# Rescheduling the first phase: deferred and paired K/V projections, reordered early loads, and Q projection issued in half-size groups

A Trainium2 kernel in raw Bass for eight cores, reviewed for correctness before it was run.

## The reference

~~~python
import numpy as np
import jax
import jax.numpy as jnp
def _softmax(x, axis=-1):
    return jax.nn.softmax(x, axis=axis)
def _gelu(x):
    return jax.nn.gelu(x, approximate=True)
def _silu(x):
    return jax.nn.silu(x)
def _sigmoid(x):
    return jax.nn.sigmoid(x)
def _layernorm(x, axis=-1, eps=1e-5):
    m = jnp.mean(x, axis=axis, keepdims=True)
    v = jnp.var(x, axis=axis, keepdims=True)
    return (x - m) / jnp.sqrt(v + eps)
def _scatter_add(tgt, idx, src, axis=0):
    return tgt.at[idx].add(src)
def _segment_sum(src, seg, n):
    return jax.ops.segment_sum(src, seg, n)
kernel_name = 'mk_sandwich_d1_jaxref_4096_aedf91'
def setup_inputs(seed: int = 0):
    np.random.seed(seed)
    _w = jnp.asarray
    def _L0_attn_setup():
        import jax, jax.numpy as jnp
        import numpy as np
        H = 32
        DH = 128
        WINDOW = 512
        SCALE = 1.0 / float(np.sqrt(DH))
        ROPE_BASE = 10000.0
        def _rope_cache(S, D, base=ROPE_BASE):
            inv_freq = 1.0 / base ** (np.arange(0, D, 2, dtype=np.float32) / D)
            t = np.arange(S, dtype=np.float32)
            f = np.outer(t, inv_freq)
            cos = np.zeros((S, D), dtype=np.float32)
            sin = np.zeros((S, D), dtype=np.float32)
            cos[:, 0::2] = np.cos(f)
            cos[:, 1::2] = np.cos(f)
            sin[:, 0::2] = np.sin(f)
            sin[:, 1::2] = np.sin(f)
            return (jnp.asarray(cos), jnp.asarray(sin))
        def _rotate_half(x):
            h = x.shape[-1] // 2
            return jnp.concatenate([-x[..., h:], x[..., :h]], axis=-1)
        def _sliding_window_attn(Q, K, V, scale, window):
            B, Hh, S, D = Q.shape
            out = jnp.zeros_like(Q)
            half = window // 2
            for i in range(0, S, half):
                end = min(i + window, S)
                Qw = Q[:, :, i:end]
                Kw = K[:, i:end]
                Vw = V[:, i:end]
                scores = jnp.einsum('bhqd,bkd->bhqk', Qw, Kw) * scale
                attn = jax.nn.sigmoid(scores)
                attn = attn / jnp.sum(attn, axis=-1, keepdims=True)
                wout = jnp.einsum('bhqk,bkd->bhqd', attn, Vw)
                if i == 0:
                    out = out.at[:, :, i:end].set(wout)
                else:
                    oe = min(i + half, S)
                    alpha = jnp.linspace(0.0, 1.0, oe - i, dtype=Q.dtype).reshape(1, 1, -1, 1)
                    blended = (1.0 - alpha) * out[:, :, i:oe] + alpha * wout[:, :, :oe - i]
                    out = out.at[:, :, i:oe].set(blended)
                    if oe < end:
                        out = out.at[:, :, oe:end].set(wout[:, :, oe - i:])
            return out
        key = jax.random.key(seed)
        k0, k1, k2, k3, k4 = jax.random.split(key, 5)
        B, S, HD = (8, 1024, 4096)
        x = jax.random.normal(k0, (B, S, HD), dtype=jnp.float32)
        Wq = jax.random.normal(k1, (HD, HD), dtype=jnp.float32) * 0.02
        Wk = jax.random.normal(k2, (DH, HD), dtype=jnp.float32) * 0.02
        Wv = jax.random.normal(k3, (DH, HD), dtype=jnp.float32) * 0.02
        Wo = jax.random.normal(k4, (HD, HD), dtype=jnp.float32) * 0.02
        return {'x': x, 'Wq': Wq, 'Wk': Wk, 'Wv': Wv, 'Wo': Wo}
    _L0_attn_in = _L0_attn_setup()
    def _L0_ffn_setup():
        import jax, jax.numpy as jnp
        import numpy as np
        R = 16
        ALPHA = 32
        SCALING = ALPHA / R
        E = 8
        TOP_K = 2
        key = jax.random.key(seed)
        ks = jax.random.split(key, 5)
        B, S, D = (4, 2048, 4096)
        x = jax.random.normal(ks[0], (B, S, D), dtype=jnp.float32)
        base_W = jax.random.normal(ks[1], (D, D), dtype=jnp.float32) * 0.02
        router_W = jax.random.normal(ks[2], (E, D), dtype=jnp.float32) * 0.02
        lora_A = jax.random.normal(ks[3], (E, D, R), dtype=jnp.float32) * 0.02
        lora_B = jax.random.normal(ks[4], (E, R, D), dtype=jnp.float32) * 0.02
        return {'x': x, 'base_W': base_W, 'router_W': router_W, 'lora_A': lora_A, 'lora_B': lora_B}
    _L0_ffn_in = _L0_ffn_setup()
    _d = {
        "L0_attn_x": _L0_attn_in["x"],
        "L0_attn_Wq": _L0_attn_in["Wq"],
        "L0_attn_Wk": _L0_attn_in["Wk"],
        "L0_attn_Wv": _L0_attn_in["Wv"],
        "L0_attn_Wo": _L0_attn_in["Wo"],
        "L0_ffn_base_W": _L0_ffn_in["base_W"],
        "L0_ffn_router_W": _L0_ffn_in["router_W"],
        "L0_ffn_lora_A": _L0_ffn_in["lora_A"],
        "L0_ffn_lora_B": _L0_ffn_in["lora_B"],
    }
    _x0 = _d["L0_attn_x"]
    _d["L0_attn_x"] = jax.random.normal(jax.random.fold_in(jax.random.key(seed), 1), (2, 4096, 4096), dtype=_x0.dtype)
    del _x0
    return _d
def reference(L0_attn_x, L0_attn_Wq, L0_attn_Wk, L0_attn_Wv, L0_attn_Wo, L0_ffn_base_W, L0_ffn_router_W, L0_ffn_lora_A, L0_ffn_lora_B):
    def _L0_attn_ref(x, Wq, Wk, Wv, Wo):
        import jax, jax.numpy as jnp
        import numpy as np
        H = 32
        DH = 128
        WINDOW = 512
        SCALE = 1.0 / float(np.sqrt(DH))
        ROPE_BASE = 10000.0
        def _rope_cache(S, D, base=ROPE_BASE):
            inv_freq = 1.0 / base ** (np.arange(0, D, 2, dtype=np.float32) / D)
            t = np.arange(S, dtype=np.float32)
            f = np.outer(t, inv_freq)
            cos = np.zeros((S, D), dtype=np.float32)
            sin = np.zeros((S, D), dtype=np.float32)
            cos[:, 0::2] = np.cos(f)
            cos[:, 1::2] = np.cos(f)
            sin[:, 0::2] = np.sin(f)
            sin[:, 1::2] = np.sin(f)
            return (jnp.asarray(cos), jnp.asarray(sin))
        def _rotate_half(x):
            h = x.shape[-1] // 2
            return jnp.concatenate([-x[..., h:], x[..., :h]], axis=-1)
        def _sliding_window_attn(Q, K, V, scale, window):
            B, Hh, S, D = Q.shape
            out = jnp.zeros_like(Q)
            half = window // 2
            for i in range(0, S, half):
                end = min(i + window, S)
                Qw = Q[:, :, i:end]
                Kw = K[:, i:end]
                Vw = V[:, i:end]
                scores = jnp.einsum('bhqd,bkd->bhqk', Qw, Kw) * scale
                attn = jax.nn.sigmoid(scores)
                attn = attn / jnp.sum(attn, axis=-1, keepdims=True)
                wout = jnp.einsum('bhqk,bkd->bhqd', attn, Vw)
                if i == 0:
                    out = out.at[:, :, i:end].set(wout)
                else:
                    oe = min(i + half, S)
                    alpha = jnp.linspace(0.0, 1.0, oe - i, dtype=Q.dtype).reshape(1, 1, -1, 1)
                    blended = (1.0 - alpha) * out[:, :, i:oe] + alpha * wout[:, :, :oe - i]
                    out = out.at[:, :, i:oe].set(blended)
                    if oe < end:
                        out = out.at[:, :, oe:end].set(wout[:, :, oe - i:])
            return out
        B, S, HD = x.shape
        Q = (x @ Wq.T).reshape(B, S, H, DH).transpose(0, 2, 1, 3)
        K = x @ Wk.T
        V = x @ Wv.T
        cos, sin = _rope_cache(S, DH)
        Qr = Q * cos + _rotate_half(Q) * sin
        Kr = K * cos + _rotate_half(K) * sin
        out = _sliding_window_attn(Qr, Kr, V, SCALE, WINDOW)
        out = out.transpose(0, 2, 1, 3).reshape(B, S, HD)
        return out @ Wo.T
    def _L0_ffn_ref(x, base_W, router_W, lora_A, lora_B):
        import jax, jax.numpy as jnp
        import numpy as np
        R = 16
        ALPHA = 32
        SCALING = ALPHA / R
        E = 8
        TOP_K = 2
        base = jnp.einsum('bsd,od->bso', x, base_W)
        logits = jnp.einsum('bsd,ed->bse', x, router_W)
        probs = jax.nn.softmax(logits.astype(jnp.float32), axis=-1)
        top_vals, top_idx = jax.lax.top_k(probs, TOP_K)
        rw = top_vals / jnp.sum(top_vals, axis=-1, keepdims=True)
        w_dense = jnp.sum(jax.nn.one_hot(top_idx, E, dtype=rw.dtype) * rw[..., None], axis=-2).astype(x.dtype)
        mid = jnp.einsum('bsd,edr->bser', x, lora_A)
        mid = mid * w_dense[..., None]
        inc = jnp.einsum('bser,erd->bsd', mid, lora_B)
        return base + inc * SCALING
    x = L0_attn_x
    x = x + _layernorm(_L0_attn_ref(_layernorm(x, axis=-1), L0_attn_Wq, L0_attn_Wk, L0_attn_Wv, L0_attn_Wo), axis=-1)
    x = x + _layernorm(_L0_ffn_ref(_layernorm(x, axis=-1), L0_ffn_base_W, L0_ffn_router_W, L0_ffn_lora_A, L0_ffn_lora_B), axis=-1)
    return x
~~~

## The kernel before

This version passed the check below.

Parts that the change does not touch are left out, as marked.

~~~python
import contextlib
import numpy as np
import concourse.bass as bass
import concourse.mybir as mybir
from concourse.bass_utils import run_bass_kernel_spmd
F32 = mybir.dt.float32
BF16 = mybir.dt.bfloat16
AF = mybir.ActivationFunctionType
ALU = mybir.AluOpType
AX = mybir.AxisListType
D = 4096
DH = 128
H = 32
TOWN = 1024
TEXT = 1536
NT = 8
NTX = 12
EPS = 1e-5
SCALE = 1.0 / float(np.sqrt(DH))
NCORES = 8
WO_SLABS = [(512 * i, 512) for i in range(7)] + [(3584, 256), (3840, 256)]
BASE_SLABS = [(512 * i, 512) for i in range(6)] + [(3584, 256), (3072, 512), (3840, 256)]
def _rope_cache(S=4096, Dh=DH, base=10000.0):
# ... lines 24 to 29 left out
    sin[:, 0::2] = np.sin(f); sin[:, 1::2] = np.sin(f)
    return cos, sin
class Sem:
    __slots__ = ("h", "n", "name")
# ... lines 34 to 37 left out
ENGINES = ("sync", "gpsimd", "tensor", "vector", "scalar")
class Prog:
# ... lines 40 to 42 left out
    def sem(self, name):
        return Sem(self.nc.alloc_semaphore(name=name), name)
    def op(self, eng, fn, waits=(), inc=None, inc_by=1):
        if inc is not None:
            inc.n += inc_by
        self.ops[eng].append((fn, tuple(waits), inc, inc_by))
    def emit(self):
        block = self.nc.Block()
        with block:
            for eng_name in ENGINES:
                oplist = self.ops[eng_name]
                def make(oplist):
                    def body(eng):
                        for fn, waits, inc, inc_by in oplist:
                            for s, v in waits:
                                if v > 0:
                                    eng.wait_ge(s.h, v)
                            inst = fn(eng)
                            if inc is not None:
                                inst.then_inc(inc.h, inc_by)
                    return body
                getattr(block, eng_name)(make(oplist))
def tok(s):
    return (s, s.n)
def build_program():
    nc = bass.Bass("TRN2", target_bir_lowering=False)
    def din(name, shape, dt=F32):
        return nc.dram_tensor(name, list(shape), dt, kind="ExternalInput").ap()
# ... lines 71 to 78 left out
    kcs = din("kcs", (TEXT, 2 * DH))
    vmask = din("vmask", (128, NTX))
    alpha_in = din("alpha_in", (128, 16))
    identity = din("identity", (128, 128))
    out_hbm = nc.dram_tensor("out", [TOWN, D], F32, kind="ExternalOutput").ap()
    x1_dram = nc.dram_tensor("x1_scratch", [TOWN, D], BF16, kind="Internal").ap()
    BASE = 16384 + 64
    CONST = BASE
    R2 = BASE + 2560
    R1 = R2 + 65536
    W = R1 + 65536
    SCR = W + 65536
    def sb(name, shape, dt, off):
        return nc.alloc_sbuf_tensor_at(name, list(shape), dt, offset=off)
    identB = sb("identB", (128, 128), BF16, CONST)
    alpha_s = sb("alpha_s", (128, 16), F32, CONST + 256)
    vmask_s = sb("vmask_s", (128, NTX), F32, CONST + 320)
    urs = sb("urs", (128, 32), F32, CONST + 384)
    st = sb("st", (128, NT, 8, 6), F32, CONST + 704)
# ... lines 98 to 120 left out
    krT = sb("krT", (128, TEXT), BF16, SCR)
    v_aug = sb("v_aug", (128, NTX, 130), BF16, SCR + 3072)
    ct1 = [sb(f"ct1_{i}", (128, 128), F32, SCR + 6208 + 512 * i) for i in range(4)]
    ct2 = [sb(f"ct2_{i}", (128, 128), F32, SCR + 8256 + 512 * i) for i in range(4)]
    cbl = [sb(f"cbl_{i}", (128, 128), BF16, SCR + 10304 + 256 * i) for i in range(4)]
    QR_OFF = [W + 16384, W + 18432, W + 30720, SCR + 11328]
# ... lines 127 to 132 left out
    SLOT_OFF = [W + 49152, W + 57344, W, W + 8192, W + 16384, W + 24576, W + 32768, W + 40960]
# ... lines 134 to 144 left out
    ps_all = es.enter_context(nc.psum_tensor("ps_all", [128, 4096], F32))
    ps = [ps_all[:, 512 * i:512 * (i + 1)] for i in range(8)]
    P = Prog(nc)
# ... lines 148 to 152 left out
    s_kcs = [P.sem(f"s_kcs{i}") for i in range(4)]
    s_wkv = P.sem("s_wkv")
    s_wq = [P.sem(f"s_wq{i}") for i in range(4)]
    s_f = P.sem("s_f")
# ... lines 157 to 165 left out
    s_kev = P.sem("s_kev")
    s_q = P.sem("s_q")
    s_rm = P.sem("s_rmul")
    s_rp = P.sem("s_rp")
# ... lines 170 to 177 left out
    s_ae = P.sem("s_ae")
    P.op("gpsimd", lambda e: e.dma_start(out=identB[:, :], in_=identity[:, :]), inc=s_id, inc_by=16)
    ID_READY = tok(s_id)
    P.op("scalar", lambda e: e.dma_start(out=vmask_s[:, :], in_=vmask[:, :]), inc=s_vm, inc_by=16)
    VM_READY = tok(s_vm)
    P.op("scalar", lambda e: e.dma_start(out=alpha_s[:, :], in_=alpha_in[:, :]), inc=s_c, inc_by=16)
    C_READY = tok(s_c)
    def use_table(func):
        P.op("scalar", lambda e: e.activation(out=small[:, 60:72], in_=vmask_s[:, :], func=func),
             waits=[VM_READY])
    ORDER = [2, 3, 4, 5, 6, 7, 8, 9, 0, 1, 10, 11]
    xap_tok, t1_tok, krp_tok, x_half = {}, {}, {}, {}
    def load_x(i):
        buf, ext = i % 3, ORDER[i]
        x_half[i] = []
        for k in range(2):
            P.op("sync", lambda e, k=k: e.dma_start(
                    out=xst[buf][:, 2048 * k:2048 * (k + 1)],
                    in_=x_ext[ext * 128:(ext + 1) * 128, 2048 * k:2048 * (k + 1)]),
                 waits=([xap_tok[i - 3]] if i >= 3 and k == 0 else []), inc=s_x[buf][k], inc_by=16)
            x_half[i].append(tok(s_x[buf][k]))
    kcs_tok = {}
    def load_kcs(i):
        buf, ext = i % 4, ORDER[i]
        P.op("sync", lambda e: e.dma_start(out=kcs_s[buf][:, :], in_=kcs[ext * 128:(ext + 1) * 128, :]),
             waits=([krp_tok[i - 4]] if i >= 4 else []), inc=s_kcs[buf], inc_by=16)
        kcs_tok[i] = tok(s_kcs[buf])
    ln1_in = {}
    def ln1_stats(i):
        buf, q = i % 3, i & 1
        for k in range(8):
            P.op("vector", lambda e, k=k: e.bn_stats(st[:, q, k, :], xst[buf][:, 512 * k:512 * (k + 1)]),
                 waits=([x_half[i][k // 4]] if k % 4 == 0 else []), inc=(s_f if k == 7 else None))
        P.op("vector", lambda e: e.bn_aggr(mv[q], st[:, q, :, :]),
             waits=[tok(s_f)] + ([xap_tok[i - 2]] if i >= 2 else []), inc=s_f)
        P.op("vector", lambda e: e.tensor_scalar(lnv[q], mv[q][:, 1:2], EPS, None, ALU.add),
             waits=[tok(s_f)], inc=s_f)
        P.op("vector", lambda e: e.tensor_scalar(mv[q][:, 0:1], mv[q][:, 0:1], -1.0, None, ALU.mult), inc=s_f)
        ln1_in[i] = tok(s_f)
    def ln1_apply(i):
# ... lines 218 to 222 left out
        P.op("scalar", lambda e: e.activation(out=negmr[q], in_=mv[q][:, 0:1], func=AF.Copy, scale=rstd[q]),
             waits=[tok(s_fa)], inc=s_fa)
        P.op("scalar", lambda e: e.activation(out=xn[q][:, :], in_=xst[buf][:, :], func=AF.Identity,
                                              scale=rstd[q], bias=negmr[q]),
             waits=[tok(s_fa)] + t1_tok.get(i - 2, []), inc=s_xap)
        xap_tok[i] = tok(s_xap)
    def ln1_view(i):
        ext = ORDER[i]
        if 2 <= ext < 10:
            return lambda d0, d1: ln1T[:, d0:d1, (ext - 2) * 128:(ext - 1) * 128]
        return lambda d0, d1: halo[i & 1][:, d0:d1, :]
    T1_BANK = [0, 1, 7]
    t1_free = [[], [], []]
    ev_tok, kv_tok = {}, {}
    def ln1_tr(i, g):
        q, bk = i & 1, g % 3
        pb = ps[T1_BANK[bk]].bitcast(BF16)
        for k in range(8):
            dt = 8 * g + k
            P.op("tensor", lambda e, k=k, dt=dt: e.transpose(
                    pb[:, k * 128:(k + 1) * 128], xn[q][:, dt * 128:(dt + 1) * 128], identB[:, :]),
                 waits=([xap_tok[i], ID_READY] + t1_free[bk]) if k == 0 else [],
                 inc=(s_t1 if k == 7 else None))
        t1_tok[i] = [tok(s_t1)]
        src = pb.rearrange("p (a b) -> p a b", a=8)
        dst = ln1_view(i)(8 * g, 8 * g + 8)
        halo_free = [kv_tok[i - 2]] if ORDER[i] in (10, 11) and g == 0 else []
        if g < 3:
            P.op("scalar", lambda e: e.activation(out=dst, in_=src, func=AF.Copy),
                 waits=[tok(s_t1)] + halo_free, inc=s_t1a)
            t1_free[bk] = [tok(s_t1a)]
            ev_tok.setdefault(i, []).append(tok(s_t1a))
    def ln1_ev3(i):
        pb = ps[T1_BANK[0]].bitcast(BF16)
        src = pb.rearrange("p (a b) -> p a b", a=8)
        dst = ln1_view(i)(24, 32)
        halo_free = [kv_tok[i - 2]] if ORDER[i] in (10, 11) else []
        P.op("vector", lambda e: e.tensor_copy(dst, src), waits=t1_tok[i] + halo_free, inc=s_t1v)
        t1_free[0] = [tok(s_t1v)]
        ev_tok[i].append(tok(s_t1v))
    kvb_free = [[], []]
    def kv_mm(i, d0, d1):
        bk = i & 1
        view = ln1_view(i)
        for d in range(d0, d1):
            P.op("tensor", lambda e, d=d: e.matmul(
                    ps[2 + bk][:, 0:256], view(d, d + 1), wkv_s[:, d, :], start=(d == 0), stop=(d == 31)),
                 waits=([WKV_READY] + ev_tok[i] + kvb_free[bk]) if d == 0 else [],
                 inc=(s_kv if d == 31 else None))
        if d1 == 32:
            kv_tok[i] = tok(s_kv)
    ktp_tok = {}
    def k_rope(i):
        bk, ext = i & 1, ORDER[i]
        kb = ps[2 + bk]
        cs = kcs_s[i % 4]
        P.op("vector", lambda e: e.tensor_mul(km1[bk][:, :], kb[:, 0:128], cs[:, 0:128]),
             waits=[kv_tok[i], kcs_tok[i]] + ktp_tok.get(i - 2, []))
        P.op("vector", lambda e: e.tensor_mul(km2[bk][:, 0:64], kb[:, 64:128], cs[:, 128:192]))
        P.op("vector", lambda e: e.tensor_mul(km2[bk][:, 64:128], kb[:, 0:64], cs[:, 192:256]), inc=s_krp)
        krp_tok[i] = tok(s_krp)
        P.op("vector", lambda e: e.tensor_copy(v_aug[:, ext, 1:129], kb[:, 128:256]), inc=s_vcp)
        kvb_free[bk] = [tok(s_vcp)]
    def k_tr(i):
        bk, ext = i & 1, ORDER[i]
        P.op("tensor", lambda e: e.matmul(ps[6][:, 0:128], km1[bk][:, :], identB[:, :], start=True, stop=False),
             waits=[krp_tok[i], tok(s_kev)])
        P.op("tensor", lambda e: e.matmul(ps[6][:, 0:128], km2[bk][:, :], identB[:, :], start=False, stop=True),
             inc=s_ktp)
        ktp_tok[i] = [tok(s_ktp)]
        P.op("scalar", lambda e: e.activation(out=krT[:, ext * 128:(ext + 1) * 128], in_=ps[6][:, 0:128],
                                              func=AF.Copy),
             waits=[tok(s_ktp)], inc=s_kev)
    wq_val, wq_done = {}, {}
    def wq_slot(h):
        return [2, 3, 2, 3][h] if h < 4 else [0, 1, 2, 3][(h - 4) % 4]
    def load_wq(h, waits):
        sl = wq_slot(h)
        P.op("gpsimd", lambda e: e.dma_start(out=wslot[sl][:, :], in_=wqp[h, :, :]),
             waits=waits, inc=s_wq[sl], inc_by=16)
        wq_val[h] = tok(s_wq[sl])
    qb_free = [[], []]
    s_tok, rp_tok = {}, {}
    Q_JOBS = [(0, 0), (1, 0), (0, 1), (1, 1)] + [(h, hf) for h in range(2, H) for hf in range(2)]
    def q_group(n):
        j, g = n // 4, n % 4
        h, hf = Q_JOBS[j]
        bk = j & 1
        reg = ps[4 + bk][:, :]
        wt = wslot[wq_slot(h)]
        for d in range(8 * g, 8 * g + 8):
            ws = []
            if g == 0 and d == 0:
                ws = qb_free[bk] + [wq_val[h]]
                if h == 0:
                    ws = ws + [x for i in range(4 * hf, 4 * hf + 4) for x in ev_tok[i]]
            P.op("tensor", lambda e, d=d: e.matmul(
                    reg, wt[:, d * 128:(d + 1) * 128], ln1T[:, d, 512 * hf:512 * (hf + 1)],
                    start=(d == 0), stop=(d == 31)),
                 waits=ws, inc=(s_q if d == 31 else None))
        if g == 3 and hf == 1:
            wq_done[h] = tok(s_q)
        return (h, hf, bk, tok(s_q)) if g == 3 else None
    def q_rope(job):
        h, hf, bk, ready = job
        reg = ps[4 + bk]
        cols = slice(512 * hf, 512 * (hf + 1))
        P.op("vector", lambda e: e.tensor_mul(qm1[:, :], reg, cosT_s[:, cols]),
             waits=[ready, CS_READY, tok(s_rp)])
        P.op("vector", lambda e: e.tensor_mul(qm2[0:64, :], reg[64:128, :], sinS_s[64:128, cols]))
        P.op("vector", lambda e: e.tensor_mul(qm2[64:128, :], reg[0:64, :], sinS_s[0:64, cols]),
             inc=s_rm)
        qb_free[bk] = [tok(s_rm)]
        P.op("vector", lambda e: e.tensor_add(qrT[h % 4][:, cols], qm1[:, :], qm2[:, :]),
             waits=[tok(s_rm)] + ([s_tok[4 * (h - 4) + 2 * hf + 1]] if h >= 4 else []), inc=s_rp)
        rp_tok[(h, hf)] = tok(s_rp)
    pending = []
    q_pos = [0]
    wq_late = []
    def q_next():
        if q_pos[0] >= 4 * len(Q_JOBS):
            return
        job = q_group(q_pos[0])
        q_pos[0] += 1
        if job is not None:
            pending.append(job)
            h = job[0]
            if job[1] == 1:
                nxt = h + 2 if h < 2 else h + 4
                if nxt in (6, 7):
                    wq_late.append(nxt)
                elif nxt < H:
                    load_wq(nxt, [wq_done[h]])
                else:
                    slot_free[nxt - H] = [wq_done[h]]
                    load_piece(nxt - H)
    def ropes():
        while pending:
            q_rope(pending.pop(0))
    use_table(AF.Exp)
    load_x(0)
    for h4 in range(2):
        P.op("gpsimd", lambda e, h4=h4: e.dma_start(
                out=wkv_s[:, 16 * h4:16 * (h4 + 1), :],
                in_=wkv[:, 4096 * h4:4096 * (h4 + 1)].rearrange("p (d c) -> p d c", d=16)),
             waits=([x_half[0][1]] if h4 == 0 else []), inc=s_wkv, inc_by=16)
    WKV_READY = tok(s_wkv)
    P.op("gpsimd", lambda e: e.dma_start(out=cosT_s[:, :], in_=cosT[:, :]), inc=s_cs, inc_by=16)
    P.op("gpsimd", lambda e: e.dma_start(out=sinS_s[:, :], in_=sinS[:, :]), inc=s_cs, inc_by=16)
    CS_READY = tok(s_cs)
    load_kcs(0)
    load_x(1)
    load_kcs(1)
    load_x(2)
    load_kcs(2)
    load_kcs(3)
    def start_stage(i):
        if i >= 1 and i - 1 < NTX:
            for g in range(3):
                ln1_tr(i - 1, g)
        if i >= 2:
            kv_mm(i - 2, 0, 32)
        if i >= 1 and i - 1 < NTX:
            ln1_tr(i - 1, 3)
            ln1_ev3(i - 1)
        if i >= 2:
            k_rope(i - 2)
            if i + 2 < NTX:
                load_kcs(i + 2)
        if i + 1 < NTX:
            ln1_stats(i + 1)
        if i < NTX:
            ln1_apply(i)
            if i + 3 < NTX:
                load_x(i + 3)
        if i == 1:
            load_wq(0, [x_half[2][1]])
        if i == 4:
            load_wq(1, [x_half[5][1]])
        if i == NTX:
            load_wq(4, t1_tok[NTX - 1])
            load_wq(5, t1_tok[NTX - 1])
    ln1_stats(0)
    Q_AHEAD = 32
    for i in range(NTX + 2):
        start_stage(i)
        if i >= 3 and i - 3 < NTX:
            k_tr(i - 3)
        if i == NTX:
            use_table(AF.Sigmoid)
        if i >= 4:
            for _ in range(2 if i < 8 else 4):
                if q_pos[0] < Q_AHEAD:
                    q_next()
            ropes()
    for h in wq_late:
        load_wq(h, [wq_done[h - 4]])
    k_tr(NTX - 1)
    while q_pos[0] < Q_AHEAD:
        q_next()
    ropes()
    KR_READY = tok(s_kev)
    KV_DONE = tok(s_kv)
    V_READY = tok(s_vcp)
    for col in (0, 129):
        P.op("vector", lambda e, col=col: e.tensor_copy(v_aug[:, :, col], vmask_s[:, :]),
             waits=[VM_READY], inc=s_vcp)
    V1_READY = tok(s_vcp)
    T1_DONE = t1_tok[NTX - 1] + ev_tok[NTX - 1]
    sg_free = [[], [], []]
    ps_sc_free = [list(T1_DONE) + kvb_free[0] + kvb_free[1]]
    av_free = [[KR_READY], [KR_READY]]
    at_free = [[V_READY]]
    cbl_free = [[], [], [], []]
    sg_tok, av_tok, cc_tok, ae_tok = {}, {}, {}, {}
    def scores(k):
        h, c = k // 4, k % 4
        for j in range(6):
            ws = []
            if j == 0:
                ws = ps_sc_free[0] + [rp_tok[(h, c // 2)]] + ([KR_READY] if k == 0 else [])
            P.op("tensor", lambda e, j=j: e.matmul(
                    ps[j // 2][:, (j % 2) * 256:(j % 2) * 256 + 256],
                    krT[:, 256 * c + 128 * j:256 * c + 128 * j + 128],
                    qrT[h % 4][:, 256 * c:256 * c + 256], start=True, stop=True),
                 waits=ws, inc=(s_sc if j == 5 else None))
        s_tok[k] = tok(s_sc)
    def sigmoid(k):
        b = k % 3
        P.op("scalar", lambda e: e.activation(out=sig[b][:, :], in_=ps_all[:, 0:1536], func=AF.Sigmoid,
                                              scale=SCALE),
             waits=[s_tok[k]] + sg_free[b] + ([KV_DONE] if k == 0 else []), inc=s_sg)
        ps_sc_free[0] = [tok(s_sg)]
        sg_tok[k] = tok(s_sg)
    def attn_v(k):
        c, b = k % 4, k % 3
        for qh in range(2):
            for j in range(6):
                o0, o1, v0, v1 = [(0, 129, 1, 130), (128, 258, 0, 130), (257, 386, 0, 129)][j // 2]
                ws = []
                if j == 0:
                    ws = av_free[qh] + ([sg_tok[k]] if qh == 0 else []) + ([V1_READY] if k == 0 else [])
                P.op("tensor", lambda e, j=j, qh=qh, o0=o0, o1=o1, v0=v0, v1=v1: e.matmul(
                        ps[6 + qh][:, o0:o1],
                        sig[b][:, j * 256 + qh * 128:j * 256 + qh * 128 + 128],
                        v_aug[:, 2 * c + j, v0:v1], start=(j == 0), stop=(j == 5),
                        skip_group_check=True),
                     waits=ws, inc=(s_av if j == 5 else None))
        av_tok[k] = tok(s_av)
        sg_free[b] = [tok(s_av)]
    av2 = ps_all[:, 3072:4096].rearrange("p (b c) -> p b c", b=2)
    def combine(k):
        c, q = k % 4, k & 1
        o = 16 * q
        ur = urs[:, o:o + 4].rearrange("p (b c) -> p b c", b=2)
        uu = urs[:, o + 4:o + 8].rearrange("p (b c) -> p b c", b=2)
        P.op("vector", lambda e: e.reciprocal(ur, av2[:, :, 128:258:129]), waits=[av_tok[k]], inc=s_u)
        P.op("vector", lambda e: e.tensor_mul(uu, ur, alpha_s[:, 4 * c:4 * c + 4].rearrange(
                "p (b c) -> p b c", b=2)), waits=[tok(s_u), C_READY], inc=s_u)
        u_ready = tok(s_u)
        P.op("vector", lambda e: e.tensor_add(urs[:, o + 8:o + 10], uu[:, :, 0], uu[:, :, 1]),
             waits=[u_ready], inc=s_u)
        u2_ready = tok(s_u)
        for qh in range(2):
            i = 2 * q + qh
            P.op("scalar", lambda e, i=i, qh=qh: e.activation(
                    out=ct1[i][:, :], in_=ps[6 + qh][:, 0:128], func=AF.Copy,
                    scale=urs[:, o + 4 + 2 * qh:o + 5 + 2 * qh]),
                 waits=[u_ready], inc=s_ca)
            ca = tok(s_ca)
            P.op("vector", lambda e, i=i, qh=qh: e.scalar_tensor_tensor(
                    ct2[i][:, :], ps[6 + qh][:, 129:257], urs[:, o + 8 + qh:o + 9 + qh], ct1[i][:, :],
                    ALU.mult, ALU.add),
                 waits=[ca, u2_ready], inc=s_cb)
            P.op("vector", lambda e, i=i, qh=qh: e.scalar_tensor_tensor(
                    cbl[i][:, :], ps[6 + qh][:, 258:386], urs[:, o + 5 + 2 * qh:o + 6 + 2 * qh], ct2[i][:, :],
                    ALU.mult, ALU.add),
# ... lines 500 to 503 left out
    def attn_tr(k):
        h, c, q = k // 4, k % 4, k & 1
        for qh in range(2):
            P.op("tensor", lambda e, qh=qh: e.transpose(
                    at_pb[:, qh * 128:(qh + 1) * 128], cbl[2 * q + qh][:, :], identB[:, :]),
                 waits=([cc_tok[k]] + at_free[0]) if qh == 0 else [], inc=(s_at if qh == 1 else None))
        cbl_free[2 * q] = [tok(s_at)]
        cbl_free[2 * q + 1] = [tok(s_at)]
# ... lines 512 to 516 left out
    def slab_pieces(widths, first_piece):
        out, i = [], first_piece
        for c0, w in widths:
# ... lines 520 to 524 left out
            out.append(lst)
        return out
    WO_P = slab_pieces(WO_SLABS, 0)
    BA_P = slab_pieces(BASE_SLABS, 32)
# ... lines 529 to 556 left out
    slot_free = [[] for _ in range(8)]
    def load_piece(i, extra=()):
        sl = i % 8
        P.op("gpsimd", lambda e: e.dma_start(out=wslot[sl][:, :], in_=wall[i, :, :]),
             waits=list(slot_free[sl]) + list(extra), inc=s_w[sl], inc_by=16)
        w_val[i] = tok(s_w[sl])
    rid_free = [[], []]
    rid_val = {}
    def load_rider(s):
        par = s & 1
        c0, w = BASE_SLABS[s]
        P.op("gpsimd", lambda e: e.dma_start(out=rid[par][:, 0:w], in_=b_all[:, c0:c0 + w]),
             waits=rid_free[par], inc=s_rid[par], inc_by=16)
        rid_val[s] = tok(s_rid[par])
    bank_free = [[] for _ in range(8)]
    bank_i = [0]
    def take_bank():
        b = bank_i[0] % 4
        bank_i[0] += 1
        return b
    def proj_mms(reg, lhsT, t, pieces, d0, d1, first_waits, is_last_tile, is_first_tile,
                 close):
        for d in range(d0, d1):
            i, lo, ndt, w = [q for q in pieces if q[1] <= d < q[1] + q[2]][0]
            rhs = wslot[i % 8][:, (d - lo) * w:(d - lo + 1) * w]
            ws = list(first_waits) if d == d0 else []
            if is_first_tile and d == lo:
                ws.append(w_val[i])
            end = close and d == 31
            rel = is_last_tile and d == lo + ndt - 1
            inc = s_grp if end else (s_wrel if rel else None)
            P.op("tensor", lambda e, rhs=rhs, d=d: e.matmul(
                    reg, lhsT[:, d, t * 128:(t + 1) * 128], rhs,
                    start=(d == 0), stop=(end and d == 31)),
                 waits=ws, inc=inc)
            if rel and inc is not None:
                slot_free[i % 8] = [tok(inc)]
    def evac_group(b, w, dst):
        reg = ps[b][:, 0:w]
        P.op("scalar", lambda e: e.activation(out=dst, in_=reg, func=AF.Copy),
             waits=[tok(s_grp)], inc=s_gev)
        bank_free[b] = [tok(s_gev)]
        return tok(s_gev)
    stats_in = {}
    def emit_stats(t, k, src, waits):
        P.op("vector", lambda e: e.bn_stats(st[:, t, k, :], src), waits=waits, inc=s_lnd)
        stats_in[t] = tok(s_lnd)
    def wo_group(s, t):
        c0, w = WO_SLABS[s]
        if s == 0 and t < 2:
            b, d0 = 4 + t, FILL_D
        else:
            b, d0 = take_bank(), 0
        proj_mms(ps[b][:, 0:w], attn_T, t, WO_P[s], d0, 32, bank_free[b] + ([ATTN_READY] if s == 0 else []),
                 t == NT - 1, t == 0, True)
        ev = evac_group(b, w, proj[:, t, c0:c0 + w])
        if s < 7:
            emit_stats(t, s, proj[:, t, c0:c0 + w], [ev])
        return ev
    def ln_head(t, waits, q):
        P.op("vector", lambda e: e.bn_aggr(mv[q][:, :], st[:, t, :, :]), waits=list(waits), inc=s_lnd)
        P.op("vector", lambda e: e.tensor_scalar(lnv[q][:, :], mv[q][:, 1:2], EPS, None, ALU.add),
             waits=[tok(s_lnd)], inc=s_lnd)
        P.op("scalar", lambda e: e.activation(out=lnv[q][:, :], in_=lnv[q][:, :], func=AF.Ln),
             waits=[tok(s_lnd)], inc=s_lna)
        P.op("scalar", lambda e: e.activation(out=rstd[q][:, :], in_=lnv[q][:, :], func=AF.Exp, scale=-0.5),
             waits=[tok(s_lna)], inc=s_lna)
        return tok(s_lna)
    def ln_shift(q, rs):
        P.op("vector", lambda e: e.tensor_scalar(negmr[q][:, :], mv[q][:, 0:1], rstd[q][:, :], -1.0,
                                                 ALU.mult, ALU.mult),
             waits=[rs], inc=s_lnd)
        return tok(s_lnd)
    NSTEP = 4 * H
    FILL_D = 30
    fill = [(t, d) for lo, hi in ((0, 24), (24, FILL_D)) for t in range(2) for d in range(lo, hi)]
    for k in range(NSTEP + 2):
        if k < NSTEP:
            scores(k)
        if k >= 2:
            combine(k - 2)
        if k < NSTEP:
            sigmoid(k)
        ropes()
        if k < NSTEP:
            while q_pos[0] < min(4 * len(Q_JOBS), Q_AHEAD + (224 * (k + 1) + 124) // 125):
                q_next()
        if k >= 125:
            for t, d in fill[12 * (k - 125):12 * (k - 124)]:
                proj_mms(ps[4 + t][:, 0:512], attn_T, t, WO_P[0], d, d + 1,
                         (qb_free[t] + [ae_tok[4 * FILL_D - 1]]) if d == 0 else [], False, t == 0, False)
        if 1 <= k <= NSTEP:
            attn_v(k - 1)
        if k >= 2:
            attn_tr(k - 2)
    ATTN_READY = tok(s_ae)
    PS_FREE = [ATTN_READY]
    SCR_FREE = [ATTN_READY]
    for sl in (4, 5):
        slot_free[sl] = [tok(s_rp), s_tok[NSTEP - 1]]
    for sl in (6, 7):
        slot_free[sl] = [av_tok[NSTEP - 1]]
    for b in range(4):
        bank_free[b] = list(PS_FREE)
    for i in range(4, 8):
        load_piece(i)
    P.op("gpsimd", lambda e: e.dma_start(out=ar_s[:, :, :], in_=ar_all.rearrange("p (d c) -> p d c", d=32)),
         waits=SCR_FREE, inc=s_ar, inc_by=16)
    AR_READY = tok(s_ar)
    load_rider(0)
    load_rider(1)
    for s in range(7):
        for t in range(NT):
            wo_group(s, t)
        for i, _, _, _ in (BA_P[0] if s == 6 else WO_P[7] + WO_P[8] if s == 5 else WO_P[s + 2]):
            load_piece(i)
    for t in range(NT):
        wo_group(7, t)
    xr_free = [list(slot_free[4]), list(slot_free[5])]
    xr_val = {}
    def load_xr(t):
        par = t & 1
        P.op("gpsimd", lambda e: e.dma_start(out=xr[par][:, :], in_=x_ext[(t + 2) * 128:(t + 3) * 128, :]),
             waits=xr_free[par], inc=s_xr[par], inc_by=16)
        xr_val[t] = tok(s_xr[par])
    last_ev = {}
    rs_a, rs_c, x1_tok, sp_tok, xn_tok, t2_tok, mg_tok = {}, {}, {}, {}, {}, {}, {}
    def w_last(t):
        last_ev[t] = wo_group(8, t)
    def st_a(t):
        emit_stats(t, 7, proj[:, t, 3584:4096], [last_ev[t]])
        rs_a[t] = ln_head(t, [stats_in[t]], 0)
    def st_b(t):
        nm = ln_shift(0, rs_a[t])
        P.op("vector", lambda e: e.tensor_scalar(proj[:, t, :], proj[:, t, :], rstd[0][:, :], negmr[0][:, :],
                                                 ALU.mult, ALU.add),
             waits=[nm], inc=s_n1)
        par = t & 1
        P.op("vector", lambda e: e.tensor_add(proj[:, t, :], proj[:, t, :], xr[par][:, :]),
             waits=[tok(s_n1), xr_val[t]], inc=s_x1)
        x1_tok[t] = tok(s_x1)
        xr_free[par] = [x1_tok[t]]
        P.op("sync", lambda e: e.dma_start(out=x1_dram[t * 128:(t + 1) * 128, :], in_=proj[:, t, :]),
             waits=[x1_tok[t]], inc=s_sp[par], inc_by=16)
        sp_tok[t] = tok(s_sp[par])
    def st_c(t):
        for k in range(8):
            emit_stats(t, k, proj[:, t, 512 * k:512 * (k + 1)], [x1_tok[t]] if k == 0 else [])
        rs_c[t] = ln_head(t, [stats_in[t]], 1)
    def st_d(t):
        nm = ln_shift(1, rs_c[t])
        P.op("vector", lambda e: e.tensor_scalar(proj[:, t, :], proj[:, t, :], rstd[1][:, :], negmr[1][:, :],
                                                 ALU.mult, ALU.add),
             waits=[nm, sp_tok[t]], inc=s_xn)
        xn_tok[t] = tok(s_xn)
    t2_free = [list(bank_free[4]), list(bank_free[5])]
    def tr_group(t, g):
        bk = g & 1
        pb = ps[4 + bk].bitcast(BF16)
        for k in range(8):
            dt = 8 * g + k
            P.op("tensor", lambda e, k=k, dt=dt: e.transpose(
                    pb[:, k * 128:(k + 1) * 128], proj[:, t, dt * 128:(dt + 1) * 128], identB[:, :]),
                 waits=([xn_tok[t]] + t2_free[bk]) if k == 0 else [],
                 inc=(s_t2 if k == 7 else None))
        P.op("scalar", lambda e: e.activation(
                out=ln2T[:, 8 * g:8 * g + 8, t * 128:(t + 1) * 128],
                in_=pb.rearrange("p (a b) -> p a b", a=8), func=AF.Copy),
             waits=[tok(s_t2)], inc=s_t2e)
        t2_free[bk] = [tok(s_t2e)]
        t2_tok[t] = tok(s_t2e)
    rbank_free = [list(PS_FREE)]
    rsb_free = [[]]
    def router_mm(t):
        for d in range(32):
            P.op("tensor", lambda e, d=d: e.matmul(
                    ps[6][:, 0:136], ln2T[:, d, t * 128:(t + 1) * 128], ar_s[:, d, :],
                    start=(d == 0), stop=(d == 31)),
                 waits=([t2_tok[t], AR_READY] + rbank_free[0]) if d == 0 else [],
                 inc=(s_rm if d == 31 else None))
        P.op("scalar", lambda e: e.activation(out=rsb[:, :], in_=ps[6][:, 0:136], func=AF.Copy),
             waits=[tok(s_rm)] + rsb_free[0], inc=s_rme)
        rbank_free[0] = [tok(s_rme)]
    def router_chain(t):
        lg = rsb[:, 128:136]
        P.op("vector", lambda e: e.max(mx8[:, :], lg), waits=[tok(s_rme)], inc=s_rch)
        P.op("vector", lambda e: e.tensor_scalar(dlog[:, :], lg, mx8[:, 0:1], None, ALU.subtract),
             waits=[tok(s_rch)], inc=s_rch)
        P.op("scalar", lambda e: e.activation(out=edl[:, :], in_=dlog[:, :], func=AF.Exp),
# ... lines 746 to 769 left out
    def base_close(s, t, b, extra):
# ... lines 771 to 775 left out
        if t == NT - 1:
            rid_free[par] = [tok(s_grp)]
        return evac_group(b, w, proj[:, t, c0:c0 + w])
    def base_group(s, t):
        b = take_bank()
        proj_mms(ps[b][:, 0:BASE_SLABS[s][1]], ln2T, t, BA_P[s], 0, 32, bank_free[b] + [t2_tok[t]],
                 t == NT - 1, t == 0, False)
        return base_close(s, t, b, [])
    def w_split(t):
        b = take_bank()
# ... lines 786 to 790 left out
        def done():
            last_ev[t] = evac_group(b, w, proj[:, t, c0:c0 + w])
        return part, done
    LEAD = 4
    load_xr(0)
# ... lines 796 to 855 left out
    def load_x1(t, c):
        i = 4 * (t & 1) + c
        P.op("gpsimd", lambda e: e.dma_start(
                out=x1c[i][:, :], in_=x1_dram[t * 128:(t + 1) * 128, 1024 * c:1024 * (c + 1)]),
             waits=x1_free[i] + ([sp_tok[NT - 2], sp_tok[NT - 1]] if t == 0 and c == 0 else []),
             inc=s_x1l[i], inc_by=16)
        x1_val[(t, c)] = tok(s_x1l[i])
    out_bufs = []
# ... lines 864 to 869 left out
    def fin_apply(t, c):
# ... lines 871 to 876 left out
        zq[(t, c)] = (dst, tok(s_z), o)
        if c == 3 and t < 6:
            for k in range(2):
                out_bufs.append((oprj[t][:, 1024 * k:1024 * (k + 1)], [tok(s_z)], s_ox[2 * t + k]))
    def fin_add(t, c):
# ... lines 882 to 886 left out
        P.op("sync", lambda e: e.dma_start(
                out=out_hbm[t * 128:(t + 1) * 128, c * 1024:(c + 1) * 1024], in_=dst),
             waits=[tok(s_za)], inc=o, inc_by=16)
        out_bufs.append((dst, [tok(o)], o))
        if t + 2 < NT:
# ... lines 892 to 909 left out
    for t in range(NT):
# ... lines 911 to 919 left out
        for c in range(4):
            if t == 0 and c >= 2:
                fin_add(0, c - 2)
            fin_apply(t, c)
# ... lines 924 to 927 left out
    es.close()
    return nc
def _host_inputs(inputs):
    x = np.asarray(inputs["L0_attn_x"])
# ... lines 932 to 935 left out
    def col_blocks(wt, w):
        n = wt.shape[1]
        return wt.reshape(32, 128, n // w, w).transpose(2, 1, 0, 3).reshape(n // w, 128, 32 * w)
    wqp = np.ascontiguousarray(col_blocks(Wq.T, 128))
    wkv = np.ascontiguousarray(col_blocks(np.concatenate([Wk.T, Wv.T], axis=1), 256)[0])
    woT = Wo.T
    baseT = baseW.T
    def pieces(wt, slabs):
        out = []
        for c0, w in slabs:
            ndt = 4096 // w
            for k in range(32 // ndt):
                blk = wt[k * ndt * 128:(k + 1) * ndt * 128, c0:c0 + w]
                out.append(blk.reshape(ndt, 128, w).transpose(1, 0, 2).reshape(128, 4096))
        return out
    wall = np.stack(pieces(woT, WO_SLABS) + pieces(baseT, BASE_SLABS))
    a_cols = loraA.transpose(1, 0, 2).reshape(D, 128)
# ... lines 953 to 959 left out
    for core in range(NCORES):
        b, q = core // 4, core % 4
        t0 = 1024 * q
        x_ext_a = np.zeros((TEXT, D), dtype=np.float32)
        lo = max(0, t0 - 256); hi = min(4096, t0 + 1280)
        x_ext_a[lo - (t0 - 256): hi - (t0 - 256)] = x[b, lo:hi]
        own = slice(t0, t0 + TOWN)
# ... lines 967 to 969 left out
        kcs_a[lo - (t0 - 256): hi - (t0 - 256)] = np.concatenate(
            [cos[lo:hi], -sin[lo:hi, :64], sin[lo:hi, 64:]], axis=1)
        vmask_a = np.ones((128, NTX), dtype=np.float32)
        if q == 3:
            vmask_a[:, 10:12] = 0.0
        alpha_a = np.zeros((128, 16), dtype=np.float32)
        for c in range(4):
            a = lin.copy()
            if q == 0 and c == 0:
                a = np.ones(256, dtype=np.float32)
            for qh in range(2):
# ... lines 981 to 986 left out
        })
    return in_maps
def kernel(**inputs):
    in_maps = _host_inputs(inputs)
# ... lines 991 to 993 left out
    for core in range(NCORES):
        b, q = core // 4, core % 4
        out[b, 1024 * q:1024 * (q + 1)] = res.results[core]["out"]
    return out
~~~

## The change

The change reorders the LN1, K/V and Q pipeline at the front of the kernel. The first three x tiles and the first Q weight are loaded ahead of the K/V weight. K/V projections start at stage 5 and run in pairs, through the tables `KV_AT` and `KT_AT`, until they catch up with the LN1 tiles. Q projection work is cut into groups of four matmuls instead of eight, so that it spreads more evenly over the early stages and the attention steps.

~~~diff
--- before.py
+++ after.py
@@ -304,14 +304,14 @@
     qb_free = [[], []]
     s_tok, rp_tok = {}, {}
     Q_JOBS = [(0, 0), (1, 0), (0, 1), (1, 1)] + [(h, hf) for h in range(2, H) for hf in range(2)]
     def q_group(n):
-        j, g = n // 4, n % 4
+        j, g = n // 8, n % 8
         h, hf = Q_JOBS[j]
         bk = j & 1
         reg = ps[4 + bk][:, :]
         wt = wslot[wq_slot(h)]
-        for d in range(8 * g, 8 * g + 8):
+        for d in range(4 * g, 4 * g + 4):
             ws = []
             if g == 0 and d == 0:
                 ws = qb_free[bk] + [wq_val[h]]
                 if h == 0:
@@ -319,11 +319,11 @@
             P.op("tensor", lambda e, d=d: e.matmul(
                     reg, wt[:, d * 128:(d + 1) * 128], ln1T[:, d, 512 * hf:512 * (hf + 1)],
                     start=(d == 0), stop=(d == 31)),
                  waits=ws, inc=(s_q if d == 31 else None))
-        if g == 3 and hf == 1:
+        if g == 7 and hf == 1:
             wq_done[h] = tok(s_q)
-        return (h, hf, bk, tok(s_q)) if g == 3 else None
+        return (h, hf, bk, tok(s_q)) if g == 7 else None
     def q_rope(job):
         h, hf, bk, ready = job
         reg = ps[4 + bk]
         cols = slice(512 * hf, 512 * (hf + 1))
@@ -339,9 +339,9 @@
     pending = []
     q_pos = [0]
     wq_late = []
     def q_next():
-        if q_pos[0] >= 4 * len(Q_JOBS):
+        if q_pos[0] >= 8 * len(Q_JOBS):
             return
         job = q_group(q_pos[0])
         q_pos[0] += 1
         if job is not None:
@@ -360,59 +360,62 @@
         while pending:
             q_rope(pending.pop(0))
     use_table(AF.Exp)
     load_x(0)
+    load_x(1)
+    load_x(2)
+    load_wq(0, [x_half[1][1]])
     for h4 in range(2):
         P.op("gpsimd", lambda e, h4=h4: e.dma_start(
                 out=wkv_s[:, 16 * h4:16 * (h4 + 1), :],
                 in_=wkv[:, 4096 * h4:4096 * (h4 + 1)].rearrange("p (d c) -> p d c", d=16)),
-             waits=([x_half[0][1]] if h4 == 0 else []), inc=s_wkv, inc_by=16)
+             waits=([x_half[2][1]] if h4 == 0 else []), inc=s_wkv, inc_by=16)
     WKV_READY = tok(s_wkv)
     P.op("gpsimd", lambda e: e.dma_start(out=cosT_s[:, :], in_=cosT[:, :]), inc=s_cs, inc_by=16)
     P.op("gpsimd", lambda e: e.dma_start(out=sinS_s[:, :], in_=sinS[:, :]), inc=s_cs, inc_by=16)
     CS_READY = tok(s_cs)
-    load_kcs(0)
-    load_x(1)
-    load_kcs(1)
-    load_x(2)
-    load_kcs(2)
-    load_kcs(3)
+    KV_AT = {5: [0, 1], 6: [2, 3], 7: [4, 5], 8: [6], 9: [7], 10: [8], 11: [9], 12: [10], 13: [11]}
+    KT_AT = {s + 1: KV_AT[s] for s in KV_AT}
+    Q_AT = {4: 8, 6: 4, 7: 4}
     def start_stage(i):
         if i >= 1 and i - 1 < NTX:
             for g in range(3):
                 ln1_tr(i - 1, g)
-        if i >= 2:
-            kv_mm(i - 2, 0, 32)
-        if i >= 1 and i - 1 < NTX:
+        for j in KT_AT.get(i, []):
+            k_tr(j)
+        for n, j in enumerate(KV_AT.get(i, [])):
+            kv_mm(j, 0, 32)
+            if n == 0 and i - 1 < NTX:
+                ln1_tr(i - 1, 3)
+                ln1_ev3(i - 1)
+            k_rope(j)
+            if j + 4 < NTX:
+                load_kcs(j + 4)
+        if i not in KV_AT and i >= 1:
             ln1_tr(i - 1, 3)
             ln1_ev3(i - 1)
-        if i >= 2:
-            k_rope(i - 2)
-            if i + 2 < NTX:
-                load_kcs(i + 2)
         if i + 1 < NTX:
             ln1_stats(i + 1)
         if i < NTX:
             ln1_apply(i)
             if i + 3 < NTX:
                 load_x(i + 3)
-        if i == 1:
-            load_wq(0, [x_half[2][1]])
+        if i == 2:
+            for j in range(4):
+                load_kcs(j)
         if i == 4:
-            load_wq(1, [x_half[5][1]])
+            load_wq(1, [x_half[4][1]])
         if i == NTX:
             load_wq(4, t1_tok[NTX - 1])
             load_wq(5, t1_tok[NTX - 1])
     ln1_stats(0)
-    Q_AHEAD = 32
+    Q_AHEAD = 64
     for i in range(NTX + 2):
         start_stage(i)
-        if i >= 3 and i - 3 < NTX:
-            k_tr(i - 3)
         if i == NTX:
             use_table(AF.Sigmoid)
         if i >= 4:
-            for _ in range(2 if i < 8 else 4):
+            for _ in range(Q_AT.get(i, 0) if i < 8 else 8):
                 if q_pos[0] < Q_AHEAD:
                     q_next()
             ropes()
     for h in wq_late:
@@ -638,9 +641,9 @@
         if k < NSTEP:
             sigmoid(k)
         ropes()
         if k < NSTEP:
-            while q_pos[0] < min(4 * len(Q_JOBS), Q_AHEAD + (224 * (k + 1) + 124) // 125):
+            while q_pos[0] < min(8 * len(Q_JOBS), Q_AHEAD + (448 * (k + 1) + 124) // 125):
                 q_next()
         if k >= 125:
             for t, d in fill[12 * (k - 125):12 * (k - 124)]:
                 proj_mms(ps[4 + t][:, 0:512], attn_T, t, WO_P[0], d, d + 1,
~~~

## The check

The check is the build for the chip, then a run in the instruction-level simulator with its race detector on. The run must end, and the outputs must be finite and agree with the reference within bounds. The ways it can end:

A. it passes
B. a data race: two accesses to the same memory (SBUF, PSUM or DRAM) that nothing orders, a PSUM bank conflict among them
C. a semaphore race: a wait that different increments can meet, or an increment or clear that is not ordered with a wait and can change what the wait sees
D. deadlock or hang: instructions wait on each other for ever, whether the build finds the cycle, the simulator stops, or the run times out
E. NaN or inf turns up in an output or on the way
F. wrong values: finite, but they differ from the reference by more than the check allows
G. a read of memory that was never written or still holds another tile's data, or an access out of bounds
H. the build refuses the kernel: no space, an operand or instruction that the hardware rules do not allow, or a check of the builder such as low-precision accumulation
I. the chip stops the program with an error

## The review, before the run

**Coverage.** `KV_AT` lists tiles 0 to 11 once each, over stages 5 to 13. `KT_AT` shifts each entry by one stage. Its stage 14 never runs, but tile 11 is handled by the remaining `k_tr(NTX - 1)`. `ln1_tr(i-1, 3)` and `ln1_ev3` are issued once per tile: stages 1–4 use the `i not in KV_AT` branch and stages 5–12 use `n == 0`. Stage 13 issues neither, which is right.

**K/V banks 2 and 3.** `kv_mm(j)` waits on `kvb_free[j & 1]`, which the preceding `k_rope(j-2)` has already set. Paired tiles use different banks. Safe.

**`km1`/`km2` reuse.** This is the doubtful place, because `ktp_tok.get(i - 2, [])` drops the wait silently if `k_tr` has not been emitted.
- Stage 6 emits `k_tr(0)` and `k_tr(1)` before `k_rope(2)` and `k_rope(3)`.
- Stage 7 emits `k_tr(2)` and `k_tr(3)` before ropes 4 and 5.
- Stage 8 emits `k_tr(4)` and `k_tr(5)` before rope 6. Rope 7 at stage 9 needs `ktp_tok[5]`, and later stages keep the same distance.

No token is missing. Bank 6 between back-to-back `k_tr` calls is guarded by `tok(s_kev)`.

**kcs buffers.** Loads 0–3 go out at stage 2, before the first rope at stage 5. `load_kcs(j + 4)` follows `k_rope(j)` and waits on `krp_tok[j]`. The last such load is tile 11, at stage 9.

**Deadlock on the sync queue.** `load_kcs(4)` and `load_kcs(5)` now sit ahead of `load_x(8)`. They need `krp_tok[0]` and `krp_tok[1]`, which need `kv_mm(1)`, `ln1_tr(4, 3)` and x tile 4, loaded at stage 1. At stage 6, `load_x(9)` sits behind the ropes of tiles 2 and 3, which need nothing past x tile 5 in PE order. No cycle.

**gpsimd queue.** It waits on x tiles 1, 2 and 4, all issued on sync without depending on anything on gpsimd behind the identity load. Waiting on `x_half` while later loads raise the same semaphore was already the pattern before.

**Halo reuse.** `ln1_tr(10, 0)` at stage 11 needs `kv_tok[8]`, set at stage 10. Tile 11 at stage 12 needs `kv_tok[9]`, set at stage 11.

**Q prefix.** Eight groups run at stage 4, four each at stages 6 and 7, and eight at each of stages 8–13: 8 + 4 + 4 + 48 = 64 = `Q_AHEAD`.
- Job (0,0) at stage 4 waits on `ev_tok[0..3]`; tile 3's last evacuation is emitted earlier in that stage.
- Job (0,1) at stage 8 waits on `ev_tok[4..7]`, which is likewise complete.
- Job (1,0) stays open in bank 5 over stages 6–7, and nothing else uses that bank.
- `wq_val[1]` exists from stage 4. Weights 2 and 3 wait on `wq_done`.
- `d == 31` falls in `g == 7`, so `s_q` still increments once per job.

**Q in attention.** 64 + 448 = 512 is reached at k = 124, so the last rope is at 125.
- Scores for (31,1) come at k = 126. Job (31,0) finishes at 122, its rope is at 123 and its scores are at 124. With job number m = 2h + hf, the general bound holds for m up to 63.
- At most four groups per step against eight per job means `q_rope` of job m−2 is emitted before job m opens its bank.
- `s_tok` used by `q_rope` exists: job 8 ropes at step 2 and needs step 1.
- `fill` at k ≥ 125 comes after `ropes()`, so `qb_free` is current, and pieces 0–3 have been loaded.

**Phase boundary.** `KR_READY`, `KV_DONE`, `V_READY` and `T1_DONE` are still taken after all their producers.

**Numerics, layouts.** Every matmul, operand and accumulation order within a bank is the same as before.

**Least trusted.** SBUF offsets in left-out lines could alias a buffer that is now written earlier (`wslot[2]`, `qrT[0]`). Both were already written with no release wait on an earlier owner, so the memory appears to have been free from the start.

Chances: A 91%, B 3%, C 1%, D 2%, E 0.5%, F 1%, G 0.5%, H 0.5%, I 0.5%.
Forecast: A

## The result

The version passed the check. It also gave the right result on a Trainium2 chip.

## An earlier try

An earlier version of this change failed with a data race:

~~~text
RaceCondition: Single-core race (core 0)
READ(km1_0_65) without proper synchronization with prior op WRITE(km1_0_65) which is DVE instruction #96, but this READ is only synchronized with DVE instructions through #83.
Prior Instruction I-13040 : DVE TensorTensor out=[dt.bfloat16@km1_0_65_set:[[128, 128], [1, 128]]] in=[dt.float32@ps_all_set+1024:[[4096, 128], [1, 128]], dt.float32@kcs2_63_set:[[256, 128], [1, 128]]] op=AluOpType.mult 
Current Instruction I-1041 :  PE Matmult out=[dt.float32@ps_all_set+3072:[[4096, 128], [1, 128]]] in=[dt.bfloat16@identB_43_set:[[128, 128], [1, 128]], dt.bfloat16@km1_0_65_set:[[128, 128], [1, 128]]] start_tensor_calc=True stop_tensor_calc=False tile_size=(128, 128) tile_position=(0, 0) 
~~~

From that version to this one:

~~~diff
--- before.py
+++ after.py
@@ -374,18 +374,20 @@
     P.op("gpsimd", lambda e: e.dma_start(out=sinS_s[:, :], in_=sinS[:, :]), inc=s_cs, inc_by=16)
     CS_READY = tok(s_cs)
     KV_AT = {5: [0, 1], 6: [2, 3], 7: [4, 5], 8: [6], 9: [7], 10: [8], 11: [9], 12: [10], 13: [11]}
     KT_AT = {s + 1: KV_AT[s] for s in KV_AT}
     Q_AT = {4: 8, 6: 4, 7: 4}
     def start_stage(i):
         if i >= 1 and i - 1 < NTX:
             for g in range(3):
                 ln1_tr(i - 1, g)
+        for j in KT_AT.get(i, []):
+            k_tr(j)
         for n, j in enumerate(KV_AT.get(i, [])):
             kv_mm(j, 0, 32)
             if n == 0 and i - 1 < NTX:
                 ln1_tr(i - 1, 3)
                 ln1_ev3(i - 1)
             k_rope(j)
             if j + 4 < NTX:
                 load_kcs(j + 4)
         if i not in KV_AT and i >= 1:
@@ -399,20 +401,18 @@
                 load_x(i + 3)
         if i == 2:
             for j in range(4):
                 load_kcs(j)
         if i == 4:
             load_wq(1, [x_half[4][1]])
         if i == NTX:
             load_wq(4, t1_tok[NTX - 1])
             load_wq(5, t1_tok[NTX - 1])
-        for j in KT_AT.get(i, []):
-            k_tr(j)
     ln1_stats(0)
     Q_AHEAD = 64
     for i in range(NTX + 2):
         start_stage(i)
         if i == NTX:
             use_table(AF.Sigmoid)
         if i >= 4:
             for _ in range(Q_AT.get(i, 0) if i < 8 else 8):
                 if q_pos[0] < Q_AHEAD:
~~~

## Why

**km1/km2, decided by the earlier try.** `k_rope(j)` overwrites `km1[j & 1]` and `km2[j & 1]`. Its guard is `ktp_tok.get(i - 2, [])`, which is an empty list if `k_tr(j - 2)` has not yet been emitted. The earlier try emitted `k_tr` at the end of the stage.

Vector instructions can be counted from 1 in that version, taking the left-out lines to hold none:
- `ln1_stats(0)` and stages 0 to 3 give 58.
- Stage 4 adds 1 + 11 + 4, giving 74.
- Stage 5 uses 75 for `ln1_ev3(4)`, 76–79 for `k_rope(0)`, 80–83 for `k_rope(1)` and 84–94 for `ln1_stats(6)`.
- Stage 6 uses 95 for `ln1_ev3(5)`, and 96 is the first multiply of `k_rope(2)`, which writes `km1[0]`.

This matches the tool's "DVE instruction #96" and its operand `kcs2_63`. The "#83" is the V copy of `k_rope(1)`, which `kv_mm(3)` awaits through `kvb_free[1]`. The read is `k_tr(0)`, emitted after both ropes, and its own wait, `krp_tok[0]`, is older than #83. Nothing ordered the tile 2 write against the tile 0 read.

In the passing version stage 6 emits `k_tr(0)` and `k_tr(1)` first. `k_rope(2)` and `k_rope(3)` then find `ktp_tok[0]` and `ktp_tok[1]` and wait on them. Stage 7 (tiles 2 and 3 before 4 and 5) and stage 8 (tile 4 before 6) follow the same pattern. That move is the whole printed difference between the race and the pass.

**Bank 6.** The paired `k_tr` calls share `ps[6][:, 0:128]`. Each waits on `tok(s_kev)`, so the second starts only after the Scalar engine has emptied the first.

**Evacuations before K/V.** `kv_mm(j)` waits on the tokens that `ev_tok[j]` holds when it is emitted. `ln1_ev3` appends the fourth. In the table's tightest entries, tile 5 at stage 7 and tiles 6 to 11 at stages 8 to 13, `kv_mm(j)` runs at stage `j + 2` and `ln1_ev3(j)` at stage `j + 1`, so all four are present. A table that listed tile j first at stage `j + 1` would have called `kv_mm(j)` before `ln1_ev3(j)`, with three tokens and no error at the lookup (not run).

**Q banks 4 and 5.** A job opens its bank with `qb_free[bk]` as recorded at that moment. Eight groups make a job, and `ropes()` follows each stage from 4 on and runs once per attention step. A stage adds at most eight groups and a step at most four, so the job two back has been roped before its bank reopens. Keeping `g == 3` with `n // 8` would have ended a job at `d == 15` with a token older than its last matmul (not run).

**Q against scores.** Job m = 2h + hf is needed at step 2m. After step 2m − 2 the limit is 64 plus the ceiling of 7.168m − 3.584 groups. For m = 63 that is exactly 512 at step 124, with the rope at 125 and the scores at 126. There is no spare group. A slower rate that left this rope unemitted would raise a missing key in `rp_tok[(h, c // 2)]` while the program is built (not run).

**What is not settled.** The earlier try stopped at its first race, so its output values are unknown, as is whether it held another fault. SBUF placement in left-out lines is supported only by the pass and the chip run. No timing is shown, so any gain in speed is open.

## On a chip

This version also gave the right result on a Trainium2 chip, so the question a simulator pass leaves open was answered for that run. Relative engine and DMA timing in other runs is covered only by the explicit waits in the code and each engine's program order, and speed on the chip rests on nothing shown.

## The review in hindsight

The forecast was right. The deciding step was the km1/km2 paragraph: it saw that `ktp_tok.get(i - 2, [])` "drops the wait silently if `k_tr` has not been emitted", then listed stages 6 to 9 and found each token in place. The earlier try failed in exactly that spot, with `k_tr` placed after the ropes, so the check was aimed at the real danger.

One argument was incomplete though its conclusion holds. On the sync queue the review said the ropes of tiles 2 and 3 "need nothing past x tile 5 in PE order". The Vector queue also runs in order, and `ln1_stats(6)` from stage 5 stands ahead of `k_rope(2)`, so those ropes also need x tile 6. Likewise `k_rope(0)` stands behind `ln1_stats(5)` and needs x tile 5, not only tile 4. `load_x(5)` and `load_x(6)` are issued at stages 2 and 3, ahead of the kcs loads in question, so no cycle arises.

## What to carry to other kernels

When a schedule change moves a producer or consumer in a program whose waits are recorded as it is built, check that each token exists at the moment the wait is emitted. A lookup with an empty default, such as `ktp_tok.get(i - 2, [])`, turns a wrong emission order into a missing wait instead of an error. When work on a two-deep buffer is paired, the reader of each old slot must, in such a program, be emitted before the new writer of that slot, and that writer must be ordered after it by a wait that covers it. Here that single move separated a reported race from a pass.
